# A change to a kernel

A Trainium2 kernel in Tile. Each change is traced through the code before it is run; then its result is given, and at the end why.

## The inputs

The reference program's inputs, by name, type and shape:

~~~text
x: float32 [16, 256, 256]
ctx_1024: float32 [16, 256, 256]
L0_attn_in_proj_w: float32 [256, 544]
L0_attn_conv_w: float32 [4, 1, 544]
L0_attn_conv_b: float32 [544]
L0_attn_theta: float32 [1, 1, 32, 8, 4]
L0_attn_decay_slopes: float32 [28]
L0_attn_anchor_slopes: float32 [4]
L0_attn_score_scale: float32 [32]
L0_attn_deriv_logits: float32 [3]
L0_attn_norm_scale: float32 [64]
L0_attn_W_re: float32 [32, 8]
L0_attn_W_im: float32 [32, 8]
L0_attn_out_proj_w: float32 [256, 256]
L0_xattn_Wq: float32 [256, 256]
L0_xattn_bq: float32 [256]
L0_xattn_Wk: float32 [256, 256]
L0_xattn_bk: float32 [256]
L0_xattn_Wv: float32 [256, 256]
L0_xattn_bv: float32 [256]
L0_xattn_Wo: float32 [256, 256]
L0_xattn_bo: float32 [256]
L0_ffn_W_Q: float32 [256, 256]
L0_ffn_W_K: float32 [256, 256]
L0_ffn_W_O: float32 [256, 256]
L0_ffn_W_inv: float32 [256, 256]
L0_ffn_V_fwd: float32 [8, 256, 64]
L0_ffn_W_fwd: float32 [8, 256, 64]
L0_ffn_U_fwd: float32 [8, 256, 64]
L0_ffn_b_fwd: float32 [8, 256]
L0_ffn_V_inv: float32 [8, 256, 64]
L0_ffn_W_inv_exp: float32 [8, 256, 64]
L0_ffn_U_inv: float32 [8, 256, 64]
L0_ffn_b_inv: float32 [8, 256]
L0_ffn_router_w1: float32 [256, 256]
L0_ffn_router_b1: float32 [256]
L0_ffn_router_w2: float32 [8, 256]
L0_ffn_router_b2: float32 [8]
L0_ffn_alpha_bi: float32 []
L0_ffn_expert_bias: float32 [8]
~~~

## The kernel

This version passes the check below.

~~~python
import math
from contextlib import ExitStack
import numpy as np
import concourse.bass as bass
import concourse.tile as tile
from concourse import mybir
from concourse.masks import make_identity
from concourse._compat import with_exitstack
F32 = mybir.dt.float32
U32 = mybir.dt.uint32
AF = mybir.ActivationFunctionType
ALU = mybir.AluOpType
AX = mybir.AxisListType
PSUM = bass.MemoryType.PSUM
P = 128
B, L, D = 16, 256, 256
K, H, M, A = 32, 8, 4, 4
HM = H * M
CK = 4
TOTAL = 2 * D + K
NH, DK = 16, 16
TOPK = min(max(1, int(math.log(L + 1))), L)
R, KEXP = 64, 8
KR = KEXP * R
EPS = 1e-5
NP = B // 2
NC = 2 * K
GB = P // NH
PAD = 4
MAGIC = 12582912.0
TWO_PI = 2.0 * math.pi
TWO_PI_DOWN = float(np.nextafter(np.float32(TWO_PI), np.float32(0.0)))
C_CW = 0
C_CB = 20
C_SLOPE = 25
C_SCALE = 26
C_RB1 = 27
C_NS = 29
C_DL = 31
C_AL = 34
NPV = 35
@with_exitstack
def decoder_kernel(ctx: ExitStack, tc: tile.TileContext, a: dict, out: bass.AP):
    nc = tc.nc
    V, S, G, T = nc.vector, nc.scalar, nc.gpsimd, nc.tensor
    const = ctx.enter_context(tc.tile_pool(name="const", bufs=1))
    resid = ctx.enter_context(tc.tile_pool(name="resid", bufs=1))
    def chunked(name):
        return a[name].rearrange("(c p) n -> p c n", p=P)
    def load(name, shape, chunks=False, pool=const, eng=nc.sync, tag=None):
        t = pool.tile(shape, F32, name=name, tag=tag or name)
        eng.dma_start(out=t, in_=chunked(name) if chunks else a[name])
        return t
    ident = const.tile([P, P], F32, name="ident", tag="ident")
    make_identity(nc, ident)
    w_v = const.tile([P, 2, 2, KR], F32, name="w_v", tag="w_v")
    w_c = const.tile([P, 2, 2, KR], F32, name="w_c", tag="w_c")
    w_h = const.tile([P, 2, 2, D], F32, name="w_h", tag="w_h")
    u_o = const.tile([P, 8, D], F32, name="u_o", tag="u_o")
    b_o = const.tile([2 * KEXP, D], F32, name="b_o", tag="b_o")
    with (
        tc.tile_pool(name="fold", bufs=1) as fold,
        tc.tile_pool(name="fold2", bufs=2) as fold2,
        tc.tile_pool(name="fold_ps", bufs=4, space=PSUM) as fold_ps,
    ):
        raw = {}
        for name, n in (
            ("W_Q", D), ("V_fwd", KR), ("r1t", D), ("W_K", D), ("W_fwd", KR), ("W_inv", D),
            ("W_inv_exp", KR), ("V_inv", KR), ("wot", D), ("bt", 2 * KEXP), ("U_fwd", KR), ("U_inv", KR),
        ):
            raw[name] = load(name, [P, 2, n], True, fold)
        def product(dst, left, right, n):
            for blk in range(2):
                ps = fold_ps.tile([P, 512], F32, name="fps", tag="fps")
                for c in range(2):
                    T.matmul(
                        ps[:, :n], left[:, c, blk * P : (blk + 1) * P], right[:, c, :],
                        start=c == 0, stop=c == 1,
                    )
                if blk == 0:
                    S.copy(dst[:, blk, :], ps[:, :n])
                else:
                    V.tensor_copy(dst[:, blk, :], ps[:, :n])
        def through_inverse(name, n):
            t = fold2.tile([P, 2, n], F32, name=f"inv_{name}", tag="inv")
            product(t, raw["W_inv"], raw[name], n)
            return t
        product(w_v[:, :, 0, :], raw["W_Q"], raw["V_fwd"], KR)
        product(w_h[:, :, 0, :], raw["W_Q"], raw["r1t"], D)
        product(w_c[:, :, 0, :], raw["W_K"], raw["W_fwd"], KR)
        t_v = through_inverse("W_inv_exp", KR)
        t_c = through_inverse("V_inv", KR)
        product(w_v[:, :, 1, :], raw["W_Q"], t_v, KR)
        product(w_c[:, :, 1, :], raw["W_K"], t_c, KR)
        t_h = through_inverse("r1t", D)
        product(w_h[:, :, 1, :], raw["W_Q"], t_h, D)
        for i, name in enumerate(("U_fwd", "U_inv")):
            for half in range(2):
                lo = half * 2 * P
                product(u_o[:, i * 4 + half * 2 : i * 4 + half * 2 + 2, :], raw[name][:, :, lo : lo + 2 * P], raw["wot"], D)
        ps = fold_ps.tile([P, 512], F32, name="fps", tag="fps")
        for c in range(2):
            T.matmul(ps[: 2 * KEXP, :D], raw["bt"][:, c, :], raw["wot"][:, c, :], start=c == 0, stop=c == 1)
        V.tensor_copy(b_o, ps[: 2 * KEXP, :D])
    xs = []
    def load_x(b):
        t = resid.tile([P, 2, D], F32, name=f"x{b}", tag=f"x{b}")
        nc.sync.dma_start(out=t, in_=a["x"][b].rearrange("(c p) d -> p c d", p=P))
        xs.append(t)
    for b in range(4):
        load_x(b)
    pv = load("pv", [P, NPV], eng=G)
    w_in = load("in_proj_w", [P, 2, TOTAL], True, eng=G)
    dist = load("dist", [NC, L], eng=G)
    sel_h = load("sel_h", [NC, 2, D], eng=G)
    theta = load("theta_bd", [P, 8, P], eng=G)
    sel_e = load("sel_e", [P, 4, P], eng=G)
    ones_bd = load("ones_bd", [P, 8, K], eng=G)
    w_ri = load("w_ri", [P, 2, K], eng=G)
    w_out = load("out_proj_w", [P, 2, D], True, eng=G)
    for b in range(4, B):
        load_x(b)
    f_dft = load("f_dft", [P, 2, 2 * P], True, eng=G)
    wq = load("Wq", [P, 2, D], True, eng=G)
    wkv = load("Wkv", [P, 2, 2 * D], True, eng=G)
    dc_row = load("dc_row", [1, P], eng=G)
    b_qkvo = load("b_qkvo", [1, 4 * D], eng=G)
    c_corr = load("c_corr", [P, 4, L], eng=G)
    iota_l = load("iota_l", [P, L], eng=G)
    f_roll = load("f_roll", [P, 2, 3 * P], True, eng=G)
    c_roll = load("c_roll", [P, 2, L], eng=G)
    wo = load("Wo", [P, 2, D], True, eng=G)
    w2t = load("w2t", [P, 2, KEXP], True, eng=G)
    lg_b = load("lg_b", [P, 2, KEXP], eng=G)
    rn = load("rn", [P, 2], eng=G)
    sel_w = load("sel_w", [2 * KEXP, 8, P], eng=G)
    bias_c = const.tile([P, 3], F32, name="bias_c", tag="bias_c")
    V.memset(bias_c[:, 0:1], MAGIC)
    V.memset(bias_c[:, 1:2], math.pi / 2)
    V.memset(bias_c[:, 2:3], EPS)
    b_magic, b_half_pi, b_eps = bias_c[:, 0:1], bias_c[:, 1:2], bias_c[:, 2:3]
    ones = const.tile([P, L], F32, name="ones", tag="ones")
    V.memset(ones, 1.0)
    def cumsum(dst, src):
        n = dst.shape[0]
        V.tensor_tensor_scan(dst, ones[:n], src, 0.0, ALU.mult, ALU.add)
    slope = pv[:NC, C_SLOPE : C_SLOPE + 1]
    sp = const.tile([NC, 8], F32, name="sp", tag="sp")
    S.activation(sp[:, 0:1], slope, AF.Abs)
    S.activation(sp[:, 1:2], sp[:, 0:1], AF.Exp, scale=-1.0)
    V.tensor_scalar(sp[:, 2:3], sp[:, 1:2], 2.0, None, ALU.add)
    V.reciprocal(sp[:, 3:4], sp[:, 2:3])
    V.tensor_tensor(sp[:, 4:5], sp[:, 1:2], sp[:, 3:4], ALU.mult)
    V.tensor_tensor(sp[:, 5:6], sp[:, 4:5], sp[:, 4:5], ALU.mult)
    V.memset(sp[:, 6:7], 1.0 / 17)
    for n in (15, 13, 11, 9, 7, 5, 3, 1):
        V.tensor_scalar(sp[:, 6:7], sp[:, 6:7], sp[:, 5:6], 1.0 / n, ALU.mult, ALU.add)
    V.tensor_scalar(sp[:, 6:7], sp[:, 6:7], sp[:, 4:5], -2.0, ALU.mult, ALU.mult)
    V.tensor_scalar(sp[:, 7:8], slope, 0.0, None, ALU.max)
    V.tensor_tensor(sp[:, 0:1], sp[:, 6:7], sp[:, 7:8], ALU.subtract)
    tw = const.tile([NC, L], F32, name="tw", tag="tw")
    S.activation(tw, dist, AF.Exp, scale=sp[:, 0:1])
    dl = pv[:, C_DL : C_DL + 3]
    dw = const.tile([P, 8], F32, name="dw", tag="dw")
    V.tensor_reduce(dw[:, 4:5], dl, AX.X, ALU.max)
    V.tensor_scalar(dw[:, 0:3], dl, dw[:, 4:5], None, ALU.subtract)
    S.activation(dw[:, 0:3], dw[:, 0:3], AF.Exp)
    V.tensor_reduce(dw[:, 5:6], dw[:, 0:3], AX.X, ALU.add)
    V.reciprocal(dw[:, 6:7], dw[:, 5:6])
    V.tensor_scalar(dw[:, 0:3], dw[:, 0:3], dw[:, 6:7], None, ALU.mult)
    V.tensor_scalar(dw[:, 3:4], dw[:, 2:3], -1.0, None, ALU.mult)
    V.tensor_scalar(theta, theta, 1.0 / TWO_PI, None, ALU.mult)
    for i in range(2):
        V.tensor_scalar(w_ri[:, i, :], w_ri[:, i, :], pv[:, C_NS + i : C_NS + i + 1], None, ALU.mult)
    lg_bias = const.tile([P, KEXP], F32, name="lg_bias", tag="lg_bias")
    V.tensor_tensor(lg_bias, lg_b[:, 0, :], lg_b[:, 1, :], ALU.add)
    w_scale = const.tile([P, 2, 2], F32, name="w_scale", tag="w_scale")
    V.tensor_copy(w_scale[:, :, 0], rn)
    V.tensor_scalar(w_scale[:, :, 1], rn, pv[:, C_AL : C_AL + 1], None, ALU.mult)
    def layernorm(pool, tiles, dsts):
        n = len(tiles)
        st = pool.tile([P, n, 6], F32, name="ln_st", tag="ln_st")
        mv = pool.tile([P, n, 2], F32, name="ln_mv", tag="ln_mv")
        for i, t in enumerate(tiles):
            V.bn_stats(st[:, i, :], t)
            V.bn_aggr(mv[:, i, :], st[:, i, :])
        sd = pool.tile([P, n], F32, name="ln_sd", tag="ln_sd")
        S.activation(sd, mv[:, :, 1], AF.Sqrt, bias=b_eps)
        rs = pool.tile([P, n], F32, name="ln_rs", tag="ln_rs")
        V.reciprocal(rs, sd)
        for i, (t, dst) in enumerate(zip(tiles, dsts)):
            V.tensor_scalar(dst, t, mv[:, i, 0:1], rs[:, i : i + 1], ALU.subtract, ALU.mult)
    with (
        tc.tile_pool(name="m1", bufs=1) as m1,
        tc.tile_pool(name="m2", bufs=2) as m2,
        tc.tile_pool(name="m_ps", bufs=5, space=PSUM) as m_ps,
        tc.tile_pool(name="y_ps", bufs=1, space=PSUM) as y_ps,
    ):
        def bank():
            return m_ps.tile([P, 512], F32, name="mps", tag="mps")
        def convolve(pool, tag, n, zp, ci):
            zc = pool.tile([n] + [x for x in zp.shape[1:-1]] + [L], F32, name=tag, tag=tag)
            cw = pv[:n, C_CW + 4 * ci : C_CW + 4 * ci + 4]
            cut = lambda j: zp[..., j + 1 : j + 1 + L]
            V.tensor_scalar(zc, cut(3), cw[:, 3:4], pv[:n, C_CB + ci : C_CB + ci + 1], ALU.mult, ALU.add)
            for j in (2, 1, 0):
                V.scalar_tensor_tensor(zc, cut(j), cw[:, j : j + 1], zc, ALU.mult, ALU.add)
            return zc
        def front(p):
            xT = m2.tile([P, 2, 2, L], F32, name="xT", tag="xT")
            for j in range(2):
                ps = bank()
                for db in range(2):
                    for c in range(2):
                        lo = db * L + c * P
                        T.transpose(ps[:, lo : lo + P], xs[2 * p + j][:, c, db * P : (db + 1) * P], ident)
                S.copy(xT[:, :, j, :], ps.rearrange("p (d t) -> p d t", d=2))
            zs = m1.tile([NC, PAD + L], F32, name="zs", tag="zs")
            V.memset(zs[:, :PAD], 0.0)
            ps = bank()
            for j in range(2):
                for c in range(2):
                    T.matmul(
                        ps[K * j : K * (j + 1), :L], w_in[:, c, 2 * D :], xT[:, c, j, :],
                        start=c == 0, stop=c == 1,
                    )
            S.copy(zs[:, PAD:], ps[:NC, :L])
            sc = convolve(m1, "sc", NC, zs, 4)
            V.tensor_scalar(sc, sc, pv[:NC, C_SCALE : C_SCALE + 1], 20.0, ALU.mult, ALU.min)
            V.tensor_scalar(sc, sc, -20.0, None, ALU.max)
            pw = m2.tile([NC, L], F32, name="pw", tag="pw")
            S.activation(pw, sc, AF.Exp)
            V.tensor_tensor(pw, pw, tw, ALU.mult)
            den = m2.tile([NC, L], F32, name="den", tag="den")
            cumsum(den, pw)
            V.tensor_scalar(den, den, 1e-4, None, ALU.max)
            zcs = []
            for m in range(4):
                zp = m2.tile([P, 2, PAD + L], F32, name="zp", tag="zp")
                V.memset(zp[:, :, :PAD], 0.0)
                ps = bank()
                for c in range(2):
                    T.matmul(ps, w_in[:, c, m * P : (m + 1) * P], xT[:, c, :, :], start=c == 0, stop=c == 1)
                S.copy(zp[:, :, PAD:], ps.rearrange("p (j t) -> p j t", j=2))
                zcs.append(convolve(m2, f"zc{m}", P, zp, m))
            for m in (2, 3):
                S.activation(zcs[m], zcs[m], AF.Silu)
            gs = []
            for m in range(2):
                g = m2.tile([P, 2, L], F32, name=f"g{m}", tag=f"g{m}")
                ps = bank()
                for j in range(2):
                    T.matmul(ps[:, j * L : (j + 1) * L], sel_h[:, j, m * P : (m + 1) * P], pw, start=True, stop=True)
                V.tensor_scalar(g, zcs[m], dw[:, 3:4], dw[:, 1:2], ALU.mult, ALU.add)
                V.tensor_tensor(g, g, zcs[m], ALU.mult)
                V.scalar_tensor_tensor(
                    g, g, dw[:, 0:1], ps.rearrange("p (j t) -> p j t", j=2), ALU.add, ALU.mult
                )
                gs.append(g)
            return zcs, gs, den
        def body(p, zcs, gs, den):
            ys = [y_ps.tile([P, 512], F32, name=f"y{m}", tag=f"y{m}") for m in range(2)]
            ss = y_ps.tile([NC, L], F32, name="ss", tag="ss")
            for q in range(4):
                two = (2 * q, 2 * q + 1)
                nr = m2.tile([P, 2, 512], F32, name="nr", tag="nr")
                sn = m2.tile([P, 2, 512], F32, name="sn", tag="sn")
                cs = m2.tile([P, 2, 512], F32, name="cs", tag="cs")
                for i, cb in enumerate(two):
                    ps = bank()
                    T.matmul(ps, theta[:, cb, :], zcs[cb // 4], start=True, stop=True)
                    S.activation(nr[:, i, :], ps, AF.Identity, bias=b_magic)
                    V.scalar_tensor_tensor(nr[:, i, :], nr[:, i, :], MAGIC, ps, ALU.subtract, ALU.subtract)
                S.activation(sn, nr, AF.Sin, scale=-TWO_PI_DOWN)
                S.activation(cs, nr, AF.Abs)
                S.activation(cs, cs, AF.Sin, bias=b_half_pi, scale=-TWO_PI)
                for i, cb in enumerate(two):
                    ps = bank()
                    T.matmul(ps, sel_e[:, cb % 4, :], gs[cb // 4], start=True, stop=True)
                    V.tensor_tensor(cs[:, i, :], cs[:, i, :], ps, ALU.mult)
                    V.tensor_tensor(sn[:, i, :], sn[:, i, :], ps, ALU.mult)
                re = m2.tile([P, 2, 512], F32, name="re", tag="re")
                im = m2.tile([P, 2, 512], F32, name="im", tag="im")
                for src, dst in ((cs, re), (sn, im)):
                    for i in range(2):
                        for j in range(2):
                            cumsum(dst[:, i, j * L : (j + 1) * L], src[:, i, j * L : (j + 1) * L])
                sq = m1.tile([P, 2, 512], F32, name="sq", tag="sq")
                sq2 = m1.tile([P, 2, 512], F32, name="sq2", tag="sq2")
                S.activation(sq, re, AF.Square)
                S.activation(sq2, im, AF.Square)
                G.tensor_tensor(sq, sq, sq2, ALU.add)
                for i, cb in enumerate(two):
                    row = K * (cb % 4)
                    yo = ys[cb // 4][row : row + K, :]
                    T.matmul(yo, w_ri[:, 0, :], re[:, i, :], start=True, stop=False)
                    T.matmul(yo, w_ri[:, 1, :], im[:, i, :], start=False, stop=True)
                for i, cb in enumerate(two):
                    for j in range(2):
                        T.matmul(
                            ss[K * j : K * (j + 1), :], ones_bd[:, cb, :], sq[:, i, j * L : (j + 1) * L],
                            start=cb == 0, stop=cb == 7,
                        )
            sv = m1.tile([NC, L], F32, name="sv", tag="sv")
            V.scalar_tensor_tensor(sv, den, EPS, den, ALU.mult, ALU.mult)
            V.scalar_tensor_tensor(sv, ss, 1.0 / (2 * HM), sv, ALU.mult, ALU.add)
            S.activation(sv, sv, AF.Sqrt)
            V.reciprocal(sv, sv)
            for m in range(2):
                y = zcs[2 + m]
                V.tensor_tensor(y, y, ys[m].rearrange("p (j t) -> p j t", j=2), ALU.mult)
                ps = bank()
                for j in range(2):
                    T.matmul(ps[:, j * L : (j + 1) * L], sel_h[:, j, m * P : (m + 1) * P], sv, start=True, stop=True)
                V.tensor_tensor(y, y, ps.rearrange("p (j t) -> p j t", j=2), ALU.mult)
            tiles = []
            for j in range(2):
                x = xs[2 * p + j]
                ps = bank()
                for c in range(2):
                    for m in range(2):
                        T.matmul(
                            ps[:, c * D : (c + 1) * D], zcs[2 + m][:, j, c * P : (c + 1) * P], w_out[:, m, :],
                            start=m == 0, stop=m == 1,
                        )
                V.tensor_tensor(x, x, ps.rearrange("p (c d) -> p c d", c=2), ALU.add)
                tiles += [x[:, 0, :], x[:, 1, :]]
            layernorm(m1, tiles, tiles)
        ready = front(0)
        for p in range(NP):
            after = front(p + 1) if p + 1 < NP else None
            body(p, *ready)
            ready = after
    with (
        tc.tile_pool(name="a1", bufs=1) as a1,
        tc.tile_pool(name="a2", bufs=2) as a2,
        tc.tile_pool(name="av", bufs=B) as av,
        tc.tile_pool(name="a_ps", bufs=8, space=PSUM) as a_ps,
    ):
        def bank():
            return a_ps.tile([P, 512], F32, name="aps", tag="aps")
        def split(ps, n=2):
            return ps.rearrange("p (c d) -> p c d", c=n)
        prods = [a1.tile([P, 4, P], F32, name=f"prod{g}", tag=f"prod{g}") for g in range(2)]
        vs = []
        def transform(src):
            ps = bank()
            for db in range(2):
                for c in range(2):
                    T.matmul(
                        ps[:, db * 2 * P : (db + 1) * 2 * P], src[:, c, db * P : (db + 1) * P], f_dft[:, c, :],
                        start=c == 0, stop=c == 1,
                    )
            return split(ps)
        def spectra(b):
            ct = a2.tile([P, 2, D], F32, name="ct", tag="ct", bufs=3)
            nc.sync.dma_start(out=ct, in_=a["ctx"][b].rearrange("(c p) d -> p c d", p=P))
            xf = a2.tile([P, 2, 2 * P], F32, name="xf", tag="xf")
            S.copy(xf, transform(xs[b]))
            cf = a2.tile([P, 2, 2 * P], F32, name="cf", tag="cf")
            V.tensor_copy(cf, transform(ct))
            qf = a2.tile([P, 2, D], F32, name="qf", tag="qf")
            kf = a2.tile([P, 2, D], F32, name="kf", tag="kf")
            vf = av.tile([P, 2, D], F32, name="vf", tag="vf")
            vs.append(vf)
            ps = bank()
            for f in range(2):
                o = ps[:, f * D : (f + 1) * D]
                for c in range(2):
                    T.matmul(o, xf[:, c, f * P : (f + 1) * P], wq[:, c, :], start=c == 0, stop=c == 1 and f == 1)
                if f == 0:
                    T.matmul(o, dc_row, b_qkvo[:, :D], start=False, stop=True)
            S.copy(qf, split(ps))
            for f in range(2):
                ps = bank()
                for c in range(2):
                    T.matmul(ps, cf[:, c, f * P : (f + 1) * P], wkv[:, c, :], start=c == 0, stop=c == 1 and f == 1)
                if f == 0:
                    T.matmul(ps, dc_row, b_qkvo[:, D : 3 * D], start=False, stop=True)
                S.copy(kf[:, f, :], ps[:, :D])
                V.tensor_copy(vf[:, f, :], ps[:, D:])
            pp = a2.tile([P, 4, D], F32, name="pp", tag="pp")
            G.tensor_tensor(pp[:, 0:2, :], qf, kf, ALU.mult)
            G.tensor_tensor(pp[:, 2, :], qf[:, 1, :], kf[:, 0, :], ALU.mult)
            V.tensor_tensor(pp[:, 3, :], qf[:, 0, :], kf[:, 1, :], ALU.mult)
            lo = (b % GB) * NH
            V.tensor_reduce(
                prods[b // GB][:, :, lo : lo + NH], pp.rearrange("p f (h d) -> p f h d", d=DK), AX.X, ALU.add
            )
        def choose(g):
            ps = bank()
            for i in range(4):
                T.matmul(ps[:, :L], prods[g][:, i, :], c_corr[:, i, :], start=i == 0, stop=i == 3)
            corr = a1.tile([P, L], F32, name="corr", tag="corr")
            S.copy(corr, ps[:, :L])
            m8 = a1.tile([P, 8], F32, name="m8", tag="m8")
            V.max(m8, corr)
            i8 = a1.tile([P, 8], U32, name="i8", tag="i8")
            V.max_index(i8, m8, corr)
            at = a1.tile([P, 8], F32, name="at", tag="at")
            V.tensor_copy(at, i8)
            top = a1.tile([P, 4], F32, name="top", tag="top")
            V.tensor_scalar(top[:, 0:1], m8[:, 0:1], -1.0, None, ALU.mult)
            e8 = a1.tile([P, 8], F32, name="e8", tag="e8")
            S.activation(e8, m8, AF.Exp, bias=top[:, 0:1])
            V.tensor_reduce(top[:, 1:2], e8[:, :TOPK], AX.X, ALU.add)
            V.reciprocal(top[:, 2:3], top[:, 1:2])
            V.tensor_scalar(e8, e8, top[:, 2:3], None, ALU.mult)
            w = a1.tile([P, L], F32, name="w", tag="w")
            V.tensor_scalar(w, iota_l, at[:, 0:1], e8[:, 0:1], ALU.is_equal, ALU.mult)
            one = a1.tile([P, L], F32, name="one", tag="one")
            for i in range(1, TOPK):
                V.tensor_scalar(one, iota_l, at[:, i : i + 1], e8[:, i : i + 1], ALU.is_equal, ALU.mult)
                V.tensor_tensor(w, w, one, ALU.add)
            ps = bank()
            for c in range(2):
                T.transpose(ps[:, c * P : (c + 1) * P], w[:, c * P : (c + 1) * P], ident)
            wT = a1.tile([P, 2, P], F32, name="wT", tag="wT")
            S.copy(wT, split(ps[:, : 2 * P]))
            ps = bank()
            for i in range(3):
                for c in range(2):
                    T.matmul(
                        ps[:, i * P : (i + 1) * P], f_roll[:, c, i * P : (i + 1) * P], wT[:, c, :],
                        start=c == 0, stop=c == 1,
                    )
            wf = a2.tile([P, 3, P], F32, name="wf", tag="wf")
            S.copy(wf, split(ps[:, : 3 * P], 3))
            return wf
        def rolled(b, wf):
            lo = (b % GB) * NH
            def times(eng, dst, f, kind):
                eng.tensor_tensor(
                    dst.rearrange("p (h d) -> p h d", d=DK),
                    vs[b][:, f, :].rearrange("p (h d) -> p h d", d=DK),
                    wf[:, kind, lo : lo + NH].unsqueeze(2).to_broadcast([P, NH, DK]),
                    ALU.mult,
                )
            t = a2.tile([P, 4, D], F32, name="t", tag="t")
            times(V, t[:, 0, :], 0, 0)
            times(G, t[:, 1, :], 1, 2)
            times(G, t[:, 2, :], 1, 1)
            times(V, t[:, 3, :], 0, 2)
            V.tensor_tensor(t[:, 0, :], t[:, 0, :], t[:, 1, :], ALU.add)
            V.tensor_tensor(t[:, 2, :], t[:, 2, :], t[:, 3, :], ALU.subtract)
            ps = bank()
            for cb in range(2):
                for i in range(2):
                    T.matmul(
                        ps[:, cb * L : (cb + 1) * L], t[:, 2 * i, cb * P : (cb + 1) * P], c_roll[:, i, :],
                        start=i == 0, stop=i == 1,
                    )
            aT = a2.tile([P, 2, L], F32, name="aT", tag="aT")
            S.copy(aT, split(ps))
            ps = bank()
            for c in range(2):
                o = ps[:, c * D : (c + 1) * D]
                for cb in range(2):
                    T.matmul(o, aT[:, cb, c * P : (c + 1) * P], wo[:, cb, :], start=cb == 0, stop=False)
                T.matmul(o, ones[0:1, :P], b_qkvo[:, 3 * D :], start=False, stop=True)
            V.tensor_tensor(xs[b], xs[b], split(ps), ALU.add)
        wfs = []
        for g in range(2):
            for b in range(g * GB, (g + 1) * GB):
                spectra(b)
            wfs.append(choose(g))
        for b in range(B):
            rolled(b, wfs[b // GB])
            if b % 4 == 3:
                tiles = [xs[i][:, c, :] for i in range(b - 3, b + 1) for c in range(2)]
                layernorm(a2, tiles, tiles)
    with (
        tc.tile_pool(name="f1", bufs=1) as f1,
        tc.tile_pool(name="f2", bufs=2) as f2,
        tc.tile_pool(name="f_ps", bufs=8, space=PSUM) as f_ps,
    ):
        def bank():
            return f_ps.tile([P, 512], F32, name="fps3", tag="fps3")
        for p in range(NP):
            pair = (xs[2 * p], xs[2 * p + 1])
            xT = f2.tile([P, 2, 2, L], F32, name="xT3", tag="xT3")
            cT = f2.tile([P, 2, 2, L], F32, name="cT3", tag="cT3")
            for j in range(2):
                ps = bank()
                for db in range(2):
                    for c in range(2):
                        lo = db * L + c * P
                        T.transpose(ps[:, lo : lo + P], pair[j][:, c, db * P : (db + 1) * P], ident)
                S.copy(xT[:, :, j, :], ps.rearrange("p (d t) -> p d t", d=2))
                for db in range(2):
                    cumsum(cT[:, db, j, :], xT[:, db, j, :])
            h = f2.tile([P, 2, 2, 512], F32, name="h", tag="h")
            for br in range(2):
                for rb in range(2):
                    ps = bank()
                    for c in range(2):
                        T.matmul(ps, w_h[:, c, br, rb * P : (rb + 1) * P], xT[:, c, :, :], start=c == 0, stop=c == 1)
                    S.activation(h[:, br, rb, :], ps, AF.Gelu, bias=pv[:, C_RB1 + rb : C_RB1 + rb + 1])
            ps = bank()
            for i in range(4):
                for br in range(2):
                    lo = (2 * i + br) * KEXP
                    for rb in range(2):
                        T.matmul(
                            ps[:, lo : lo + KEXP], h[:, br, rb, i * P : (i + 1) * P], w2t[:, rb, :],
                            start=rb == 0, stop=rb == 1,
                        )
            lg = f2.tile([P, 8, KEXP], F32, name="lg", tag="lg")
            lr = f2.tile([P, 8, 3], F32, name="lr", tag="lr")
            V.tensor_tensor(
                lg, ps[:, :64].rearrange("p (i k) -> p i k", k=KEXP),
                lg_bias.unsqueeze(1).to_broadcast([P, 8, KEXP]), ALU.add,
            )
            wide = lambda i: lr[:, :, i : i + 1].to_broadcast([P, 8, KEXP])
            V.tensor_reduce(lr[:, :, 0:1], lg, AX.X, ALU.max)
            V.tensor_tensor(lg, lg, wide(0), ALU.subtract)
            S.activation(lg, lg, AF.Exp)
            V.tensor_reduce(lr[:, :, 1:2], lg, AX.X, ALU.add)
            V.reciprocal(lr[:, :, 2:3], lr[:, :, 1:2])
            for j in range(2):
                part = lr[:, 4 * j : 4 * j + 4, 2]
                V.tensor_tensor(part, part, w_scale.rearrange("p c b -> p (c b)"), ALU.mult)
            V.tensor_tensor(lg, lg, wide(2), ALU.mult)
            e = f2.tile([P, 8, 512], F32, name="e", tag="e")
            for br in range(2):
                for kb in range(4):
                    cut = slice(kb * P, (kb + 1) * P)
                    pc = bank()
                    for c in range(2):
                        T.matmul(pc, w_c[:, c, br, cut], cT[:, c, :, :], start=c == 0, stop=c == 1)
                    cy = f2.tile([P, 512], F32, name="cy", tag="cy", bufs=3)
                    S.copy(cy, pc)
                    pv_ = bank()
                    for c in range(2):
                        T.matmul(pv_, w_v[:, c, br, cut], xT[:, c, :, :], start=c == 0, stop=c == 1)
                    V.tensor_tensor(e[:, br * 4 + kb, :], cy, pv_, ALU.mult)
            ps = bank()
            for i in range(4):
                T.transpose(
                    ps[: 2 * KEXP, i * P : (i + 1) * P], lg[:, 2 * i : 2 * i + 2, :].rearrange("p b k -> p (b k)"), ident
                )
            wT = f2.tile([2 * KEXP, 512], F32, name="wT3", tag="wT3")
            S.copy(wT, ps[: 2 * KEXP, :])
            for i in range(8):
                ps = bank()
                T.matmul(ps, sel_w[:, i, :], wT, start=True, stop=True)
                V.tensor_tensor(e[:, i, :], e[:, i, :], ps, ALU.mult)
            tiles, outs = [], []
            for j in range(2):
                ps = bank()
                for c in range(2):
                    o, cut = ps[:, c * D : (c + 1) * D], slice((2 * j + c) * P, (2 * j + c + 1) * P)
                    for i in range(8):
                        T.matmul(o, e[:, i, cut], u_o[:, i, :], start=i == 0, stop=False)
                    T.matmul(o, wT[:, cut], b_o, start=False, stop=True)
                V.tensor_tensor(pair[j], pair[j], ps.rearrange("p (c d) -> p c d", c=2), ALU.add)
                ot = f2.tile([P, 2, D], F32, name="ot", tag="ot", bufs=4)
                tiles += [pair[j][:, 0, :], pair[j][:, 1, :]]
                outs.append(ot)
            layernorm(f2, tiles, [o[:, c, :] for o in outs for c in range(2)])
            for j in range(2):
                nc.sync.dma_start(out=out[2 * p + j].rearrange("(c p) d -> p c d", p=P), in_=outs[j])
def _shape_constants():
    f32 = np.float32
    t = np.arange(L, dtype=np.float64)
    f = np.arange(P, dtype=np.float64)
    turn = 2.0 * np.pi * ((np.outer(t, f)) % L) / L
    cos, sin = np.cos(turn), np.sin(turn)
    alt = (-1.0) ** t
    sin_alt = sin.copy()
    sin_alt[:, 0] = alt
    sin_0 = sin.copy()
    sin_0[:, 0] = 0.0
    cos_alt = cos.copy()
    cos_alt[:, 0] = alt
    c = {"f_dft": np.hstack([cos, sin_alt]), "f_roll": np.hstack([cos, cos_alt, sin_0])}
    back = np.full((P, 1), 2.0 / L)
    back[0] = 1.0 / L
    bc, bs = back * cos.T, back * sin_0.T
    bc_alt, bs_alt = bc.copy(), bs.copy()
    bc_alt[0] = bs_alt[0] = alt / L
    c["c_corr"] = np.stack([bc, bc_alt, bs, -bs], 1) / DK
    c["c_roll"] = np.stack([bc, bs_alt], 1)
    dc = np.zeros((1, P))
    dc[0, 0] = L
    c["dc_row"] = dc
    dist = np.where(np.arange(K)[:, None] < K - A, (L - 1) - t[None, :], t[None, :])
    c["dist"] = np.tile(dist, (2, 1))
    sel_h = np.zeros((NC, 2, D))
    for j in range(2):
        for k in range(K):
            sel_h[j * K + k, j, k * H : (k + 1) * H] = 1.0
    c["sel_h"] = sel_h
    sel_e = np.zeros((P, 4, P))
    for r in range(P):
        sel_e[r, r // K, (r % K) * M : (r % K + 1) * M] = 1.0
    c["sel_e"] = sel_e
    ones_bd = np.zeros((P, 8, K))
    for r in range(P):
        for cb in range(8):
            ones_bd[r, cb, 4 * cb + r // HM] = 1.0
    c["ones_bd"] = ones_bd
    c["iota_l"] = np.tile(t[None, :], (P, 1))
    c["rn"] = (f32(1.0) / np.arange(1, L + 1, dtype=f32)).reshape(2, P).T
    sel_w = np.zeros((2 * KEXP, 8, P))
    for br in range(2):
        for kb in range(4):
            for i in range(2):
                sel_w[br * KEXP + 2 * kb + i, br * 4 + kb, i * R : (i + 1) * R] = 1.0
    c["sel_w"] = sel_w
    return {n: np.ascontiguousarray(v, dtype=f32) for n, v in c.items()}
def _laid_out(i):
    f32 = np.float32
    def att(n):
        return np.asarray(i["L0_attn_" + n])
    def xat(n):
        return np.asarray(i["L0_xattn_" + n])
    def ffn(n):
        return np.asarray(i["L0_ffn_" + n])
    d = {"x": np.asarray(i["x"]), "ctx": np.asarray(i["ctx_1024"])}
    d["in_proj_w"], d["out_proj_w"] = att("in_proj_w"), att("out_proj_w")
    pv = np.zeros((P, NPV), f32)
    cw, cb = att("conv_w")[:, 0, :], att("conv_b")
    for m in range(4):
        pv[:, C_CW + 4 * m : C_CW + 4 * m + 4] = cw[:, m * P : (m + 1) * P].T
        pv[:, C_CB + m] = cb[m * P : (m + 1) * P]
    pv[:NC, C_CW + 16 : C_CW + 20] = np.tile(cw[:, 2 * D :].T, (2, 1))
    pv[:NC, C_CB + 4] = np.tile(cb[2 * D :], 2)
    pv[:NC, C_SLOPE] = np.tile(np.concatenate([att("decay_slopes"), att("anchor_slopes")]), 2)
    pv[:NC, C_SCALE] = np.tile(att("score_scale"), 2)
    pv[:, C_RB1 : C_RB1 + 2] = ffn("router_b1").reshape(2, P).T
    pv[:, C_NS : C_NS + 2] = np.tile(att("norm_scale").reshape(2, HM).T, (4, 1))
    pv[:, C_DL : C_DL + 3] = att("deriv_logits")[None, :]
    pv[:, C_AL] = ffn("alpha_bi").reshape(())
    d["pv"] = pv
    th = att("theta").reshape(K, H, M)
    bd = np.zeros((P, 8, P), f32)
    for k in range(K):
        cb8, k4 = k // 4, k % 4
        for h in range(H):
            col = (k4 * H + h) * M
            bd[32 * (cb8 % 4) + k4 * H + h, cb8, col : col + M] = th[k, h]
    d["theta_bd"] = bd
    ri = np.zeros((P, 2, K), f32)
    for k4 in range(4):
        for n, name in enumerate(("W_re", "W_im")):
            ri[k4 * HM : (k4 + 1) * HM, n, k4 * H : (k4 + 1) * H] = att(name)
    d["w_ri"] = ri
    d["Wq"], d["Wo"] = xat("Wq"), xat("Wo")
    d["Wkv"] = np.concatenate([xat("Wk"), xat("Wv")], 1)
    d["b_qkvo"] = np.concatenate([xat("bq"), xat("bk"), xat("bv"), xat("bo")])[None, :]
    d["W_Q"], d["W_K"], d["W_inv"] = ffn("W_Q"), ffn("W_K"), ffn("W_inv")
    for n in ("V_fwd", "W_fwd", "U_fwd", "V_inv", "W_inv_exp", "U_inv"):
        d[n] = ffn(n).transpose(1, 0, 2).reshape(D, KR)
    d["r1t"], d["wot"], d["w2t"] = ffn("router_w1").T, ffn("W_O").T, ffn("router_w2").T
    d["bt"] = np.concatenate([ffn("b_fwd"), ffn("b_inv")]).T
    d["lg_b"] = np.tile(np.stack([ffn("router_b2"), ffn("expert_bias")])[None], (P, 1, 1))
    return {n: np.ascontiguousarray(v) for n, v in d.items()}
def kernel(**inputs):
    import concourse.bacc as _bacc
    from concourse.bass_utils import run_bass_kernel_spmd as _run
    nc = _bacc.Bacc("TRN2", target_bir_lowering=False, num_devices=1)
    arrays, args = {}, {}
    for name, v in {**_laid_out(inputs), **_shape_constants()}.items():
        arrays[f"in_{name}"] = v
        args[name] = nc.dram_tensor(f"in_{name}", v.shape, mybir.dt.from_np(v.dtype), kind="ExternalInput").ap()
    out = nc.dram_tensor("out_0", (B, L, D), F32, kind="ExternalOutput").ap()
    with tile.TileContext(nc) as tc:
        decoder_kernel(tc, args, out)
    r = _run(nc, [arrays], core_ids=[0])
    return r.results[0]["out_0"]
~~~

## The check

Each version is built for the chip and then run in the instruction-level simulator with its race detector on. The run must end, and the outputs must be finite and agree with the reference within bounds. A version can fail by a data race, a semaphore race, a deadlock, NaN or inf, wrong values, a read of memory that it has not written, or a refusal by the build. The simulator fills memory that was never written with NaN and refuses most reads of bytes that still belong to an earlier tile. Tile gives a tile its slot at its first write; tiles of one tag take their slots in the order in which the code first writes them, while other ready work may be reordered; a deadlock over slots is found when the kernel is built.

## Change 1, to the kernel above

~~~diff
--- before.py
+++ after.py
@@ -133,7 +133,7 @@
     w2t = load("w2t", [P, 2, KEXP], True, eng=G)
     lg_b = load("lg_b", [P, 2, KEXP], eng=G)
     rn = load("rn", [P, 2], eng=G)
-    sel_w = load("sel_w", [2 * KEXP, 8, P], eng=G)
+    sel_w = load("sel_w", [P, 2, P], eng=G)
     bias_c = const.tile([P, 3], F32, name="bias_c", tag="bias_c")
     V.memset(bias_c[:, 0:1], MAGIC)
     V.memset(bias_c[:, 1:2], math.pi / 2)
@@ -497,14 +497,22 @@
                         T.matmul(ps, w_h[:, c, br, rb * P : (rb + 1) * P], xT[:, c, :, :], start=c == 0, stop=c == 1)
                     S.activation(h[:, br, rb, :], ps, AF.Gelu, bias=pv[:, C_RB1 + rb : C_RB1 + rb + 1])
             ps = bank()
+            for rb in range(2):
+                for br in range(2):
+                    T.matmul(
+                        ps[32 * br : 32 * br + KEXP, :], w2t[:, rb, :], h[:, br, rb, :], start=rb == 0, stop=rb == 1
+                    )
+            lT = f2.tile([32 + KEXP, 512], F32, name="lT", tag="lT")
+            for br in range(2):
+                S.copy(lT[32 * br : 32 * br + KEXP, :], ps[32 * br : 32 * br + KEXP, :])
+            ps = bank()
             for i in range(4):
                 for br in range(2):
                     lo = (2 * i + br) * KEXP
-                    for rb in range(2):
-                        T.matmul(
-                            ps[:, lo : lo + KEXP], h[:, br, rb, i * P : (i + 1) * P], w2t[:, rb, :],
-                            start=rb == 0, stop=rb == 1,
-                        )
+                    T.transpose(
+                        ps[:, lo : lo + KEXP], lT[32 * br : 32 * br + KEXP, i * P : (i + 1) * P],
+                        ident[32 * br : 32 * br + KEXP, 32 * br : 32 * br + KEXP],
+                    )
             lg = f2.tile([P, 8, KEXP], F32, name="lg", tag="lg")
             lr = f2.tile([P, 8, 3], F32, name="lr", tag="lr")
             V.tensor_tensor(
@@ -521,6 +529,10 @@
                 part = lr[:, 4 * j : 4 * j + 4, 2]
                 V.tensor_tensor(part, part, w_scale.rearrange("p c b -> p (c b)"), ALU.mult)
             V.tensor_tensor(lg, lg, wide(2), ALU.mult)
+            lg8 = f2.tile([P, 4, 8, 2 * KEXP], F32, name="lg8", tag="lg8")
+            V.tensor_copy(
+                lg8, lg.rearrange("p (i b) k -> p i (b k)", b=2).unsqueeze(2).to_broadcast([P, 4, 8, 2 * KEXP])
+            )
             e = f2.tile([P, 8, 512], F32, name="e", tag="e")
             for br in range(2):
                 for kb in range(4):
@@ -536,15 +548,16 @@
                     V.tensor_tensor(e[:, br * 4 + kb, :], cy, pv_, ALU.mult)
             ps = bank()
             for i in range(4):
-                T.transpose(
-                    ps[: 2 * KEXP, i * P : (i + 1) * P], lg[:, 2 * i : 2 * i + 2, :].rearrange("p b k -> p (b k)"), ident
-                )
-            wT = f2.tile([2 * KEXP, 512], F32, name="wT3", tag="wT3")
-            S.copy(wT, ps[: 2 * KEXP, :])
-            for i in range(8):
-                ps = bank()
-                T.matmul(ps, sel_w[:, i, :], wT, start=True, stop=True)
-                V.tensor_tensor(e[:, i, :], e[:, i, :], ps, ALU.mult)
+                T.transpose(ps[:, i * P : (i + 1) * P], lg8[:, i].rearrange("p r k -> p (r k)"), ident)
+            wT = f2.tile([P, 512], F32, name="wT3", tag="wT3")
+            S.copy(wT, ps)
+            for half in range(2):
+                pss = [bank() for _ in range(4)]
+                for i in range(4):
+                    rows = slice(32 * i, 32 * i + 2 * KEXP)
+                    T.matmul(pss[i], sel_w[rows, half, :], wT[rows], start=True, stop=True)
+                for i in range(4):
+                    V.tensor_tensor(e[:, 4 * half + i, :], e[:, 4 * half + i, :], pss[i], ALU.mult)
             tiles, outs = [], []
             for j in range(2):
                 ps = bank()
@@ -552,7 +565,7 @@
                     o, cut = ps[:, c * D : (c + 1) * D], slice((2 * j + c) * P, (2 * j + c + 1) * P)
                     for i in range(8):
                         T.matmul(o, e[:, i, cut], u_o[:, i, :], start=i == 0, stop=False)
-                    T.matmul(o, wT[:, cut], b_o, start=False, stop=True)
+                    T.matmul(o, wT[: 2 * KEXP, cut], b_o, start=False, stop=True)
                 V.tensor_tensor(pair[j], pair[j], ps.rearrange("p (c d) -> p c d", c=2), ALU.add)
                 ot = f2.tile([P, 2, D], F32, name="ot", tag="ot", bufs=4)
                 tiles += [pair[j][:, 0, :], pair[j][:, 1, :]]
@@ -602,11 +615,11 @@
     c["ones_bd"] = ones_bd
     c["iota_l"] = np.tile(t[None, :], (P, 1))
     c["rn"] = (f32(1.0) / np.arange(1, L + 1, dtype=f32)).reshape(2, P).T
-    sel_w = np.zeros((2 * KEXP, 8, P))
+    sel_w = np.zeros((P, 2, P))
     for br in range(2):
         for kb in range(4):
             for i in range(2):
-                sel_w[br * KEXP + 2 * kb + i, br * 4 + kb, i * R : (i + 1) * R] = 1.0
+                sel_w[32 * kb + br * KEXP + 2 * kb + i, br, i * R : (i + 1) * R] = 1.0
     c["sel_w"] = sel_w
     return {n: np.ascontiguousarray(v, dtype=f32) for n, v in c.items()}
 def _laid_out(i):
~~~

### Trace

1. The hunks, in order.
- Hunk 1: `sel_w` in `const` goes from [16, 8, 128] to [128, 2, 128].
- Hunk 2: router logits are formed transposed in one `fps3` bank at partitions 0-7 and 32-39, copied by ScalarE into new tile `lT` [40, 512] (tag `lT`, `f2`), then turned back by eight PE transposes into a second bank, columns `lo : lo + 8`.
- Hunk 3: new tile `lg8` [128, 4, 8, 16], a broadcast copy of `lg`.
- Hunk 4: four full transposes of `lg8[:, i]`; `wT` becomes [128, 512]; the `sel_w` matmuls use rows `32*i : 32*i+16` and four banks `pss` per half.
- Hunk 5: the bias matmul reads `wT[:16, cut]`.
- Hunk 6: host layout of `sel_w`.

2. Hunks 1 and 6, shapes. The host array is `np.zeros((P, 2, P))` and the tile is `[P, 2, P]`; they agree. The largest row is kb=3, br=1, i=1: 96 + 8 + 6 + 1 = 111, below 128. Per partition the tile shrinks from 4096 to 1024 bytes.

3. Hunk 2, the accumulating matmuls. Operands: `w2t[:, rb, :]` is [128, 8] stationary, `h[:, br, rb, :]` is [128, 512] moving, output [8, 512] fp32, one bank. Issue order: (rb0, br0) start into partitions 0-7; (rb0, br1) start into 32-39; (rb1, br0) add; (rb1, br1) add. Two groups are open in one bank at once. Does the second start clear the first group's written-bits? The Trainium skill, PSUM — Partial Sum Buffer, states that a starting matmul clears the bank only on the 32-partition quadrants it writes, and that groups in different quadrants of one bank are independent. Partitions 0-7 lie in quadrant 0 and 32-39 in quadrant 1, so both sums survive. Both contract over rows 0-127, so they are column tiles on disjoint partitions, which may share a bank.

4. The copies into `lT`. `S.copy(lT[32*br : 32*br+8, :], ps[32*br : 32*br+8, :])` reads only partitions the matmuls wrote, all 512 columns. Rows 8-31 of `lT` are never written. Does anything read them? The only readers are the transposes, which take `lT[0:8, ...]` and `lT[32:40, ...]`. No unwritten byte is read.

5. The eight transposes, values. Trip i=0, br=0: lo=0, input `lT[0:8, 0:128]`, identity `ident[0:8, 0:8]`, output `ps[:, 0:8]`. Trip i=0, br=1: lo=8, input `lT[32:40, 0:128]`, identity `ident[32:40, 32:40]`, output `ps[:, 8:16]`. Trip i=2, br=0: lo=32. Last trip i=3, br=1: lo=56, columns 56-63. Each diagonal block of `ident` is an 8×8 identity starting on the same partition as the data. Columns 0-63 are all written and hold token-by-expert logits at index 2i+br, the layout that `ps[:, :64].rearrange("p (i k) -> p i k")` expects. Nothing accumulates, so cleared bits do no harm.

6. The eight transposes, bank use. The operands of br=0 start at SBUF partition 0 with 8 rows; those of br=1 start at partition 32. The Trainium skill, TensorE: Matmul & The Clock Gate, states that a transpose is a matmul, that the row tile follows the start partition of the operands, and that matmuls in different row groups run concurrently, starting a few nanoseconds apart. So br=0 is row tile 0 and br=1 is row tile 32. All eight write the single tile from `ps = bank()`, on partitions 0-127, so every quadrant of that one bank is written by both row tiles. Neighbours on TensorE alternate: 0, 32, 0, 32, 0, 32, 0, 32.

7. Does anything keep them apart? The transposes write disjoint columns and read only `lT` and `ident`, so no data dependency joins one to the next. Tile gives two TensorE instructions on one bank queue order only. In-order start and end does not stop the writes from overlapping in time. The first br=1 transpose waits for the second `S.copy`, which may separate trips 1 and 2, but after that both copies are done and trips 2 through 8 carry no wait between them. The Trainium skill, PSUM — Partial Sum Buffer, states that different row tiles may not access one bank at the same time, that software must synchronise them, and that such writes into one bank and quadrant raise the collision error at four or more fp32 columns. Each write here has eight columns. The removed matmuls contracted over all 128 rows and had no row tiles. This is an unordered pair of PSUM writes, a bank conflict, met at p=0 between (i=0, br=1) and (i=1, br=0) at the latest.

8. Hunk 3. `lg` index 2i+b regroups to [128, 4, 16] with column b*8+k, repeated 8 times over r. `lg8` is fully written after the last scaling of `lg`. The access has three free dimensions and a zero step on the source only.

9. Hunk 4, transposes and `wT`. `lg8[:, i]` flattens to [128, 128], column r*16 + b*8 + k. All four transposes use the full 128 rows, so one bank is safe, and all 512 columns on 128 partitions are written before `S.copy(wT, ps)`. Row 32i + n of `wT` (r=2i, n<16) equals the old row n.

10. The `sel_w` matmuls. For half=br and i=kb, the rows 32kb..32kb+15 of `sel_w[:, br, :]` hold a one at local row br*8 + 2kb + i, columns i*64..; the old `sel_w[:, br*4+kb, :]` held the same. Example br=1, kb=2: local rows 12 and 13, target `e[:, 6, :]`. These are row tiles 0, 32, 64 and 96, each with its own tile `pss[i]`, hence its own bank. Four live banks out of `bufs=8` are released by the four VectorE multiplies, which need only `e`, finished earlier; no slot cycle forms. Starts at 0, 32, 64 and 96 are the allowed positions.

11. Hunk 5. `wT[:16, cut]` is r=0, the old content, and `b_o` is [16, 256] at partition 0. The instruction has the same partitions and shape as before.

12. SBUF in the last phase, per partition: growth is `lT` 2×2 KiB plus `lg8` 2×2 KiB, less 3 KiB from `sel_w`, a net 5 KiB. `f2` was about 8+8+16+32+6+4+8+1 = 83 KiB; `resid` is 32 KiB; `const` is about 29 KiB folded weights plus about 42 KiB loads. The sum near 191 KiB stays well under 208 KiB.

13. Weighing. Values, written bytes, slots and space close in steps 2-5 and 8-12. The one fault is step 7: transposes from row tiles 0 and 32 alternate into one PSUM bank with no wait between them, a pairing fixed by the code on every schedule. The forecast is a PSUM bank conflict reported as a race in the first trip of the last phase; a refusal at build for the same pair is the lesser possibility.

Verdict before the run: it fails with a data race (chance of passing: 22 in 100).

### Result

The version failed with a data race.

~~~text
PsumBankConflict: PSUM bank conflict (core 0): PE WRITE(fps3_4235) and the earlier PE WRITE(fps3_4235) both use PSUM bank 4, partitions 0-31, and nothing orders them: the earlier instruction is PE instruction #1219 and engine PE is only synchronized with PE instructions through #1218. PSUM collision: two Tensor Engine matmuls from different row tiles (stationary operands at SBUF partitions 0 and 32, tiling mode 32x128) write the same PSUM bank quadrant (partitions 0-127 and 0-127) without ordering. The PE array runs different row tiles of one tiling mode concurrently; on trn2 this is NRT error 1004 (PSUM_COLLISION) at 4 or more fp32 columns per matmul and silently wrong sums at 1-2 columns.
Prior Instruction I-4236 :  PE Matmult wait:S[Activation_49]>=436 out=[dt.float32@fps3_4235_set:[[512, 128], [1, 8]]] in=[dt.float32@ident_61_set:[[128, 8], [1, 8]], dt.float32@lT_4232_set:[[512, 8], [1, 128]]] start_tensor_calc=True stop_tensor_calc=True is_transpose=True tile_size=(32, 128) tile_position=(0, 0) 
Current Instruction I-4237 :  PE Matmult wait:S[Activation_49]>=437 out=[dt.float32@fps3_4235_set+8:[[512, 128], [1, 8]]] in=[dt.float32@ident_61_set+4128:[[128, 8], [1, 8]], dt.float32@lT_4232_set+16384:[[512, 8], [1, 128]]] start_tensor_calc=True stop_tensor_calc=True is_transpose=True tile_size=(32, 128) tile_position=(32, 0) 
~~~

## Trying a fix

Step 7 found this fault: I-4236 reads `lT` and `ident` from partition 0 and I-4237 from partition 32, both writing `fps3_4235` in bank 4, 8 columns each. The repair tried here gives each row tile its own bank, with `lg` reading both banks.

~~~diff
--- before.py
+++ after.py
@@ -506,18 +506,19 @@
             for br in range(2):
                 S.copy(lT[32 * br : 32 * br + KEXP, :], ps[32 * br : 32 * br + KEXP, :])
-            ps = bank()
+            pl = [bank() for _ in range(2)]
             for i in range(4):
                 for br in range(2):
-                    lo = (2 * i + br) * KEXP
                     T.transpose(
-                        ps[:, lo : lo + KEXP], lT[32 * br : 32 * br + KEXP, i * P : (i + 1) * P],
+                        pl[br][:, i * KEXP : (i + 1) * KEXP], lT[32 * br : 32 * br + KEXP, i * P : (i + 1) * P],
                         ident[32 * br : 32 * br + KEXP, 32 * br : 32 * br + KEXP],
                     )
             lg = f2.tile([P, 8, KEXP], F32, name="lg", tag="lg")
             lr = f2.tile([P, 8, 3], F32, name="lr", tag="lr")
-            V.tensor_tensor(
-                lg, ps[:, :64].rearrange("p (i k) -> p i k", k=KEXP),
-                lg_bias.unsqueeze(1).to_broadcast([P, 8, KEXP]), ALU.add,
-            )
+            for br in range(2):
+                V.tensor_tensor(
+                    lg.rearrange("p (i b) k -> p b i k", b=2)[:, br, :, :],
+                    pl[br][:, : 4 * KEXP].rearrange("p (i k) -> p i k", k=KEXP),
+                    lg_bias.unsqueeze(1).to_broadcast([P, 4, KEXP]), ALU.add,
+                )
             wide = lambda i: lr[:, :, i : i + 1].to_broadcast([P, 8, KEXP])
             V.tensor_reduce(lr[:, :, 0:1], lg, AX.X, ALU.max)
~~~

Each bank now receives transposes from one row tile only, and two live tiles never share a bank. The two additions fill `lg` at indices 2i and 2i+1, so all eight rows are written in the old layout. The logits need two of the eight `fps3` slots at once, and SBUF is unchanged. The remaining risks are the strided `lg` view and a second fault hidden behind the first, likeliest around the four-tile `sel_w` matmuls, which already have separate banks. Chance of passing: 87 in 100.

The patched version passed the check.

The run passes, which confirms that two banks for the two row tiles remove the reported conflict and that the strided `lg` view builds. The patch cures the fault and adds no wait between row tiles. It gives up one more `fps3` slot while the logits are formed, and splits the single addition into two. The patched version was not run on a chip. No other printed place needs the same repair. Separate banks were not the only possible repair: making each transpose wait for the completion of the earlier one from the other row tile would also order the writes.

## Why change 1 failed

The rule stands in the message and in the PSUM page that step 7 names: TensorE writes from different row tiles of one tiling mode into one bank and quadrant need an order between them, and queue order is not one. The wait on the second ScalarE copy does not supply it, because that copy does not itself wait for the first transpose. The logit matmuls that the change removed contracted over all 128 rows, so they shared one tile position.

A chip would be harmed too: that page reports error 1004 at four or more fp32 columns.

The trace in hindsight. Steps 6 and 7 decided the case and hold. Step 7 left open whether the wait on the second copy separates trips 1 and 2; the message reports exactly that pair, so the ScalarE wait orders nothing between them. Step 13's doubt about a build refusal is settled: the report was a race. Step 12 is false in its sum: "about 42 KiB loads" holds with the new `sel_w` already counted, so its 3 KiB is subtracted twice, and `ident`, `ones` and `tw` (2.5 KiB) are left out, so "near 191 KiB" is about 197 KiB. The space check still closes, and the patched version adds no SBUF tile.

To carry over. When a change adds matmuls or PE transposes whose operands start at different 32-partition offsets, list the PSUM tile each one writes. Two different row tiles of one tiling mode that write one bank and quadrant need an order that includes the completion of the earlier TensorE instruction, or a change that ends one of these conditions, such as separate banks. Disjoint columns do not order them, and neither does a wait on another engine's instruction unless that instruction itself comes after the earlier TensorE write.
